# A change to a kernel

A Trainium2 kernel in raw Bass. Each change is traced through the code before it is run; then its result is given, and at the end why.

## The inputs

The reference program's inputs, by name, type and shape:

~~~text
x: float32 [16, 512, 128]
adj: float32 [16, 512, 512]
L0_gnn_weight: float32 [128, 128]
L0_gnn_bias: float32 [128]
L0_ffn_Wr: float32 [128, 8]
L0_ffn_br: float32 [8]
L0_ffn_ln_g: float32 [8, 128]
L0_ffn_ln_b: float32 [8, 128]
L0_ffn_W1: float32 [8, 128, 512]
L0_ffn_b1: float32 [8, 512]
L0_ffn_W2: float32 [8, 512, 128]
L0_ffn_b2: float32 [8, 128]
~~~

## The kernel

This version passes the check below. Parts that the changes do not touch are left out, as marked.

~~~python
import concourse.bass as bass
from concourse import mybir
from contextlib import ExitStack
FP32 = mybir.dt.float32
FP32R = mybir.dt.float32r
BF16 = mybir.dt.bfloat16
I32 = mybir.dt.int32
ALU = mybir.AluOpType
ACT = mybir.ActivationFunctionType
AX = mybir.AxisListType
P = 128
LN_EPS = 1e-5
BIG = 3.0e38
def build(nc, x, adj, gnn_w, gnn_b, wr, br, ln_g, ln_b, w1, b1, w2, b2, out):
    B, N, D = x.shape
    E = wr.shape[1]
    H = w1.shape[2]
    Q = N // P
    HC = H // P
    K = 2
    TOK = B * N
    UNITS = B // 2
    UT = 2 * Q
    J = 4
    TILE = J * P
# ... lines 26 to 30 left out
    BW = HC + 1
    NS = 4
    MAXT = TOK // TILE
    MAGIC = 0x5F3759DF
    ctx = ExitStack()
    with ctx:
        def sb(name, shape, dt=FP32, stack=ctx):
            return stack.enter_context(nc.sbuf_tensor(name, shape, dt))
        def sem(name):
            return ctx.enter_context(nc.semaphore(name))
        sorted_rows = nc.dram_tensor("sorted_rows", [DUMMY + TILE, RW], FP32, kind="Internal").ap()
        result_rows = nc.dram_tensor("result_rows", [TOK * K, D], FP32, kind="Internal").ap()
        ident = sb("ident", [P, P])
        before = sb("before", [P, P], BF16)
        ones = sb("ones", [P, P], BF16)
        ones_row = sb("ones_row", [1, P])
        prefer_low = sb("prefer_low", [P, E])
# ... lines 48 to 52 left out
        br_sb = sb("br_sb", [P, E])
        VR = E * HC + 3 * E
        vecs = sb("vecs", [VR, P])
        vecT = sb("vecT", [P, VR])
# ... lines 57 to 60 left out
        x_all = sb("x_all", [P, B, Q, D])
        w1pack = sb("w1pack", [P, E, 2, H], FP32R)
        w2pack = sb("w2pack", [P, E, 2, HC * D], FP32R)
        bpack = sb("bpack", [P, E, BW])
# ... lines 65 to 68 left out
        def sa(name, shape, dt=FP32):
            return sb(name, shape, dt, part_a)
# ... lines 71 to 73 left out
        gT = [sa(f"gT{g}", [P, N]) for g in range(2)]
        z = [sa(f"z{g}", [P, Q, D]) for g in range(2)]
        zT = [sa(f"zT{g}", [P, N]) for g in range(2)]
        w1raw = [sa(f"w1raw{s}", [P, H]) for s in range(2)]
        w2raw = [sa(f"w2raw{s}", [P, HC, D]) for s in range(2)]
        w1g = sa("w1g", [P, H])
        stats = sa("stats", [P, 2, UT, 6])
        dif, spr, tot, sq, var = (sa(n, [P, 2, UT]) for n in ("dif", "spr", "tot", "sq", "var"))
        arg = sa("arg", [P, 3, UT])
        half_bits = sa("half_bits", [P, 3, UT], I32)
        guess = sa("guess", [P, 3, UT])
        newton_a = sa("newton_a", [P, 3, UT])
# ... lines 86 to 92 stand in the diff
        lg2 = sa("lg2", [P, UT, E])
        top1, top2, gap, key1, key2, e2, den = (
            sa(n, [P, UT]) for n in ("top1", "top2", "gap", "key1", "key2", "e2", "den"))
        eq1, eq2, kk1, kk2, pos = (sa(n, [P, UT, E]) for n in ("eq1", "eq2", "kk1", "kk2", "pos"))
        onehot = sa("onehot", [P, K, UT, E])
        sel = sa("sel", [P, UT, E], BF16)
        place = sa("place", [P, K, UT, E])
        sel_sum = sa("sel_sum", [P, E])
        sel_before = sa("sel_before", [P, E], BF16)
        cnt, nt, one8, t_end, t_start, base_row = (
            sa(n, [1, E]) for n in ("cnt", "nt", "one8", "t_end", "t_start", "base_row"))
        thr = sa("thr", [1, MAXT])
# ... lines 105 to 110 left out
        w1buf = [sb(f"w1buf{s}", [P, 2, H], FP32R) for s in range(2)]
# ... lines 112 to 116 left out
        h = sb("h", [P, HC, TILE])
        h_hi = [sb(f"h_hi{s}", [P, HC, TILE], FP32R) for s in range(2)]
        h_lo = [sb(f"h_lo{s}", [P, HC, TILE], FP32R) for s in range(2)]
        yT = sb("yT", [P, TILE])
        ys = [sb(f"ys{s}", [P, J, D]) for s in range(2)]
        result_row = [sb(f"result_row{s}", [P, J], I32) for s in range(2)]
        y2 = [sb(f"y2_{s}", [P, Q, K * D]) for s in range(NS)]
        fin = [sb(f"fin{s}", [P, Q, D]) for s in range(2)]
        bank = [ctx.enter_context(nc.psum_tensor(f"bank{i}", [P, 512], FP32)) for i in range(8)]
# ... lines 126 to 137 stand in the diff
        psYt = bank[6]
        x_in = [sem(f"x_in{s}") for s in range(2)]
        small_loaded = sem("small_loaded")
        adj_loaded = [sem(f"adj_loaded{g}") for g in range(2)]
        raw_in = [sem(f"raw_in{s}") for s in range(2)]
        pool_const = sem("pool_const")
        dve_const = sem("dve_const")
        vecs_turned = sem("vecs_turned")
        vecT_ready = sem("vecT_ready")
        dummy_written = sem("dummy_written")
        stats_x = sem("stats_x")
        stats_x1 = sem("stats_x1")
        norm = sem("norm")
        z_ready = sem("z_ready")
        xn_ready = sem("xn_ready")
# ... lines 153 to 157 left out
        x1_ready = sem("x1_ready")
        z_turned = sem("z_turned")
        zT_ready = sem("zT_ready")
        l_done = sem("l_done")
        rows_ready = sem("rows_ready")
        route = sem("route")
        exp_ready = sem("exp_ready")
        rank_done = sem("rank_done")
# ... lines 166 to 172 left out
        w1_in = [sem(f"w1_in{s}") for s in range(2)]
# ... lines 174 to 177 left out
        h_done = sem("h_done")
        gelu_done = sem("gelu_done")
        hi_done = sem("hi_done")
        h_split = sem("h_split")
        y_done = sem("y_done")
# ... lines 183 to 191 left out
        NORM = 20
        ROUTE = 24
        POOL_CONST = 7
        DVE_CONST = 12
        def at(u, per, k=0, step=2):
            j, b = u
            return per * b + k if j is None else j * (step * per) + (per * b + k)
        def tat(t, per, k=0):
            return at(t, per, k, NS)
# ... lines 201 to 204 left out
        def unit_slot(u, per):
            j, b = u
            r = per * (b // 2 + 1)
            return r if j is None else j * per + r
        def off(u, d):
            return (u[0], u[1] + d)
        def number(u, step, scale=1, add=0):
            j, b = u
            n = scale * b + add
            return n if j is None else j * (step * scale) + n
        def cut(n, size=1):
            return slice(n, n + size) if isinstance(n, int) else bass.ds(n, size)
        def graph(u, g):
            return cut(number(u, 2, 2, g))
        def real_unit(u):
            return u[0] is not None or 0 <= u[1] < UNITS
        def first(u):
            return u[0] is None and u[1] == 0
        def early(eng, value):
            return value if isinstance(value, int) else eng.snap(eng.to_reg(value))
# ... lines 225 to 242 left out
        def real_tile(t):
            return t[0] is not None or 0 <= t[1] < TILES
# ... lines 245 to 250 left out
        def _(sp):
# ... lines 252 to 297 left out
            def expert_of(t):
                return sp.value_load(tab_e[0:1, cut(number(t, NS))], min_val=0, max_val=E - 1)
            def row_of(t):
                return sp.value_load(tab_row[0:1, cut(number(t, NS))], min_val=0, max_val=DUMMY)
            def load_w(t, e, pack, buf, sems):
                s = t[1] % 2
                sp.dma_start(buf[s][:, :, :].rearrange("p a n -> p (a n)").bitcast(FP32),
                             pack[:, cut(e), :, :].rearrange("p o a n -> p (o a n)").bitcast(FP32)).then_inc(sems[s], 16)
            def load_rows(t, e, row):
                s = t[1] % NS
                sp.dma_start(xt[s][:, :, :].rearrange("p j c -> p (j c)"),
                             sorted_rows[bass.ds(row, TILE), :].rearrange("(p j) c -> p (j c)", j=J)).then_inc(xt_in[s], 16)
                sp.dma_start(bbuf[s][:, :], bpack[:, cut(e), :].rearrange("p o b -> p (o b)")).then_inc(xt_in[s], 16)
            sp.wait_ge(w_lo, 2 * UNITS)
            sp.wait_ge(rows_ready, 9 * UNITS)
            for b in range(2):
                e = expert_of((None, b))
                load_w((None, b), e, w1pack, w1buf, w1_in)
                load_w((None, b), e, w2pack, w2buf, w2_in)
            for u in range(2):
                sp.wait_ge(scattered[u], UNITS // 2 * UT * K * 16)
            sp.wait_ge(dummy_written, 16)
# ... lines 320 to 338 stand in the diff
                    load_w(off(t, 2), e2nd, w2pack, w2buf, w2_in)
            walk_tiles(sp, tile)
            for s in range(2):
                sp.wait_ge(y_scattered[s], (TILES + 1 - s) // 2 * J * 16)
            for s in range(NS):
                sp.dma_start(y2[s][:, :, :], res_g[s]).then_inc(y2_loaded[s], 16)
            with sp.Fori(0, B // NS - 1) as j:
                for s in range(NS):
                    sp.wait_ge(sum2, j * NS + (s + 1))
                    sp.dma_start(y2[s][:, :, :], res_g[bass.ds(j * NS + (s + NS), 1)].rearrange("o p q c -> p (o q) c"))\
                        .then_inc(y2_loaded[s], 16)
        @block.scalar
        def _(act):
            act.dma_start(wg_sb[:, :], gnn_w).then_inc(small_loaded, 16)
            act.dma_start(vecs[0:E * HC, :], b1.rearrange("e (c p) -> (e c) p", p=P)).then_inc(small_loaded, 16)
            for n, v in enumerate((ln_g, ln_b, b2)):
                act.dma_start(vecs[E * HC + n * E:E * HC + (n + 1) * E, :], v).then_inc(small_loaded, 16)
            act.dma_start(bias_row[:, :, :], gnn_b.unsqueeze(0).unsqueeze(0).to_broadcast([1, Q, D])).then_inc(small_loaded, 16)
            act.dma_start(wr_sb[:, :], wr).then_inc(small_loaded, 16)
            act.dma_start(br_sb[:, :], br.partition_broadcast(P)).then_inc(small_loaded, 16)
            def norm_x(u, g):
                p = u[1] % 2
                ready = early(act, at(u, NORM, NORM))
                act.wait_ge(pool_const, 1)
                act.wait_ge(norm, ready)
                if not first(u):
                    used = early(act, at(off(u, -1), 2, g + 1))
                    act.wait_ge(pool_const, 1)
                    act.wait_ge(g_done, used)
# ... lines 368 to 374 stand in the diff
                for r in range(Q):
                    act.wait_ge(adj_turned, at(u, UT, g * Q + r + 1))
                    act.activation(adjT[g][:, r, :], psT[r % 2][:, :], ACT.Copy).then_inc(adjT_ready, 1)
            def copy_gT(u, g):
                if not first(u):
                    act.wait_ge(w_done, at(off(u, -1), 2, g + 1))
                act.wait_ge(g_done, at(u, 2, g + 1))
                act.activation(gT[g][:, :], psG[:, :], ACT.Copy).then_inc(gT_ready, 1)
            def copy_zT(u, g):
# ... lines 384 to 390 stand in the diff
            def weights_hi(u):
                s = u[1] % 2
                e = cut(number(u, 2))
                ready = early(act, unit_slot(u, 32))
                scale = gcol[:, e]
                act.wait_ge(vecT_ready, 1)
                act.wait_ge(raw_in[s], ready)
                if not first(u):
                    used = early(act, at(off(u, -1), 2, 2))
                    act.wait_ge(vecT_ready, 1)
                    act.wait_ge(w_lo, used)
                act.activation(w1g[:, :], w1raw[s][:, :], ACT.Identity, scale=scale).then_inc(w_hi, 1)
                act.activation(w1pack[:, e, 0, :].rearrange("p o h -> p (o h)"), w1raw[s][:, :], ACT.Identity, scale=scale)\
                    .then_inc(w_hi, 1)
                act.activation(w2pack[:, e, 0, :].rearrange("p o h -> p (o h)"),
                               w2raw[s][:, :, :].rearrange("p c d -> p (c d)"), ACT.Copy).then_inc(w_hi, 1)
            def unit(u):
                if real_unit(u):
# ... lines 409 to 431 stand in the diff
                        act.wait_ge(vecT_ready, 1)
# ... lines 433 to 443 stand in the diff
                act.wait_ge(y_done, tat(t, 1, 1))
                act.activation(yT[:, :], psY[:, :], ACT.Identity, bias=bbuf[t[1] % NS][:, HC:HC + 1]).then_inc(yT_ready, 1)
            act.wait_ge(table, 20)
            gelu((None, 0))
            def tile(t):
                if real_tile(off(t, 1)):
                    gelu(off(t, 1))
                copy_yT(t)
            walk_tiles(act, tile)
# ... lines 453 to 463 left out
        def _(pe):
            def turn_adj(u, g):
                pe.wait_ge(adj_loaded[g], at(u, 16, 16))
                for r in range(Q):
                    if not (first(u) and g == 0 and r < 2):
                        pe.wait_ge(adjT_ready, at(u, UT, g * Q + r - 1))
                    for q in range(Q):
                        last = nc.tensor.transpose(psT[r % 2][:, q * P:(q + 1) * P], adj_sb[g][:, q, r * P:(r + 1) * P], ident[:, :])
                    last.then_inc(adj_turned, 1)
            def aggregate(u, g):
# ... lines 474 to 477 left out
                for r in range(Q):
                    last = nc.tensor.matmul(psG[:, :], xn[g][:, r, :], adjT[g][:, r, :], start=(r == 0), stop=(r == Q - 1))
                last.then_inc(g_done, 1)
            def project(u, g):
                if not first(u):
                    pe.wait_ge(x1_ready, at(off(u, -1), 2, g + 1))
                nc.tensor.matmul(psO[g][:, :], ones_row[:, :], bias_row[:, :, :].rearrange("o q d -> o (q d)"), start=True, stop=False)
                pe.wait_ge(gT_ready, at(u, 2, g + 1))
                for q in range(Q):
                    last = nc.tensor.matmul(psO[g][:, q * D:(q + 1) * D], gT[g][:, q * P:(q + 1) * P], wg_sb[:, :],
                                            start=False, stop=(q == Q - 1))
# ... lines 489 to 498 stand in the diff
                if not first(u) and g == 0:
                    pe.wait_ge(route, at(off(u, -1), ROUTE, 2))
                for q in range(Q):
                    last = nc.tensor.matmul(psL[:, g * Q + q, :], zT[g][:, q * P:(q + 1) * P], wr_sb[:, :], start=True, stop=True)
                if g == 1:
                    s = u[1] % 2
                    pe.wait_ge(raw_in[s], unit_slot(u, 32))
                    for c in range(HC):
                        last = nc.tensor.matmul(psB1[:, c:c + 1], w1raw[s][:, c * P:(c + 1) * P], bcol[:, cut(number(u, 2))],
                                                start=True, stop=True)
                last.then_inc(l_done, 1)
            def rank(u):
                pe.wait_ge(route, at(u, ROUTE, 15))
                nc.tensor.matmul(psR[:, :, :], before[:, :], sel[:, :, :], start=True, stop=False)
                nc.tensor.matmul(psR[:, :, :], ones[:, :], sel_before[:, :].unsqueeze(1).to_broadcast([P, UT, E]), start=False, stop=False)
                for t in range(UT - 1):
                    last = nc.tensor.matmul(psR[:, t + 1:UT, :], ones[:, :],
                                            sel[:, t:t + 1, :].to_broadcast([P, UT - 1 - t, E]), start=False, stop=(t == UT - 2))
                last.then_inc(rank_done, 1)
            def unit(u):
                if real_unit(u):
                    aggregate(u, 0)
# ... lines 521 to 538 stand in the diff
            nc.tensor.transpose(psVec, vecs[:, :], ident[0:VR, 0:VR]).then_inc(vecs_turned, 1)
            turn_adj((None, 0), 0)
            pe.wait_ge(vecT_ready, 1)
            walk(pe, unit, 0, UNITS + 2, 2, UNITS - 2)
            pe.wait_ge(route, ROUTE * UNITS)
            nc.tensor.matmul(psCnt, ones[:, :], sel_before[:, :], start=True, stop=True).then_inc(counted, 1)
            def turn_x(t):
                s = t[1] % NS
                pe.wait_ge(xt_in[s], by_slot(t, 32, NS))
                if t[0] is not None or t[1] >= 1:
                    pe.wait_ge(x_split, tat(t, 2))
                for i in range(J):
                    last = nc.tensor.transpose(psX[:, i * P:(i + 1) * P], xt[s][:, i, 0:D], ident[:, :])
# ... lines 552 to 563 left out
            def down(t):
# ... lines 565 to 568 left out
                for c in range(HC):
# ... lines 570 to 573 left out
                    last = nc.tensor.matmul(psY[:, :], lo, h_hi[p][:, c, :], start=False, stop=(c == HC - 1))
                last.then_inc(y_done, 1)
            def turn_y(t):
# ... lines 577 to 579 left out
                for i in range(J):
                    last = nc.tensor.transpose(psYt[:, i * P:(i + 1) * P], yT[:, i * P:(i + 1) * P], ident[:, :])
# ... lines 582 to 597 left out
        def _(dve):
            V = nc.vector
            V.memset(ones[:, :], 1.0).then_inc(dve_const, 1)
            V.memset(ones_row[:, :], 1.0).then_inc(dve_const, 1)
            V.memset(pad_tile[:, :, :], 0.0).then_inc(dve_const, 1)
            dve.wait_ge(dve_const, 3)
            V.memset(pad_tile[:, :, D:D + 1].bitcast(I32), NOWHERE).then_inc(dve_const, 1)
            V.memset(sel_before[:, :], 0.0).then_inc(dve_const, 1)
            V.memset(one8[:, :], 1.0).then_inc(dve_const, 1)
            V.memset(stats[:, :, :, :], 1.0).then_inc(dve_const, 1)
            dve.wait_ge(pool_const, POOL_CONST)
            V.tensor_scalar(region_of[:, :], iota_i[:, 0:E], float(REGION), None, ALU.mult).then_inc(dve_const, 1)
            V.tensor_scalar(prefer_low[:, :], iota_i[:, 0:E], -1.0, float(E), ALU.mult, ALU.add).then_inc(dve_const, 1)
            V.tensor_scalar(thr[:, :], iota_i[0:1, 0:MAXT], float(TILE), None, ALU.mult).then_inc(dve_const, 1)
# ... lines 612 to 723 stand in the diff
                dve.wait_ge(exp_ready, at(u, 1, 1))
                V.tensor_scalar(den[:, :], e2[:, :], 1.0, None, ALU.add).then_inc(route, 1)
                dve.wait_ge(route, r(16))
                V.reciprocal(rows[p][:, :, 0, D + 1], den[:, :]).then_inc(route, 1)
                dve.wait_ge(route, r(17))
                V.tensor_tensor(rows[p][:, :, 1, D + 1], rows[p][:, :, 0, D + 1], e2[:, :], ALU.mult).then_inc(route, 1)
                dve.wait_ge(rank_done, at(u, 1, 1))
                V.tensor_tensor(pos[:, :, :], psR[:, :, :], per_expert(region_of), ALU.add).then_inc(route, 1)
                dve.wait_ge(route, r(19))
                for k in range(K):
                    V.tensor_tensor(place[:, k, :, :], onehot[:, k, :, :], pos[:, :, :], ALU.mult).then_inc(route, 1)
                dve.wait_ge(route, r(21))
                with nc.allow_low_precision(reason="a sum of one whole number below 2^24 and zeros"):
                    V.tensor_reduce(slot[p][:, :, :], place[:, :, :, :], AX.X, ALU.add).then_inc(route, 1)
                V.tensor_reduce(sel_sum[:, :], sel[:, :, :].rearrange("p t e -> p e t"), AX.X, ALU.add).then_inc(route, 1)
                dve.wait_ge(route, r(23))
                V.tensor_tensor(sel_before[:, :], sel_before[:, :], sel_sum[:, :], ALU.add).then_inc(route, 1)
            def weights_lo(u):
                s = u[1] % 2
                e = cut(number(u, 2))
                dve.wait_ge(w_hi, at(u, 3, 3))
                V.tensor_tensor(w1pack[:, e, 1, :].rearrange("p o h -> p (o h)"), w1g[:, :],
                                w1pack[:, e, 0, :].rearrange("p o h -> p (o h)").bitcast(FP32), ALU.subtract).then_inc(w_lo, 1)
# ... lines 747 to 768 stand in the diff
            dve.wait_ge(vecT_ready, 1)
            V.tensor_copy(bpack[:, :, HC], b2col).then_inc(vecT_ready, 1)
            walk(dve, unit, 0, UNITS + 2, 2, UNITS - 2)
            n = [0]
            def step(ins):
                n[0] += 1
                ins.then_inc(table, 1)
                dve.wait_ge(table, n[0])
            te = [1, TILES, E]
            dve.wait_ge(counted, 1)
            step(V.tensor_copy(cnt[:, :], psCnt[0:1, :]))
            step(V.tensor_tensor(base_row[:, :], cnt[:, :], region_of[0:1, :], ALU.add))
# ... lines 781 to 807 left out
            def split_h(t, c):
                p = t[1] % 2
                if c == 0 and (t[0] is not None or t[1] >= 2):
                    dve.wait_ge(y_done, tat(off(t, -1), 1))
                if c < 2:
                    dve.wait_ge(hi_done, tat(t, 2, c + 1))
                else:
                    dve.wait_ge(gelu_done, tat(t, HC, c + 1))
                    V.tensor_copy(h_hi[p][:, c, :], h[:, c, :]).then_inc(h_split, 1)
                    dve.wait_ge(h_split, tat(t, 6, (3, 5)[c - 2]))
                V.tensor_tensor(h_lo[p][:, c, :], h[:, c, :], h_hi[p][:, c, :].bitcast(FP32), ALU.subtract).then_inc(h_split, 1)
            def finish(t):
                s, p = t[1] % NS, t[1] % 2
                if t[0] is not None or t[1] >= 2:
                    dve.wait_ge(y_scattered[p], by_slot(off(t, -2), J * 16, 2))
                V.tensor_copy(result_row[p][:, :], xt[s][:, :, D:D + 1].bitcast(I32).rearrange("p j o -> p (j o)"))\
                    .then_inc(ys_ready, 1)
                dve.wait_ge(y_turned, tat(t, 1, 1))
# ... lines 826 to 842 stand in the diff
                    split_h(off(t, 1), 2)
                    split_h(off(t, 1), 3)
            walk_tiles(dve, tile)
            finish((None, TILES - 1))
            def combine(j, s, g0):
                f = (s + g0) % 2
                xs = x_all[:, cut(s + g0 if j is None else j * NS + (s + g0)), :, :].rearrange("p o q d -> p (o q) d")
                dve.wait_ge(y2_loaded[s], 16 if j is None else j * 16 + 32)
                V.tensor_tensor(xs, xs, y2[s][:, :, 0:D], ALU.add).then_inc(sum1, 1)
                if j is not None or s >= 2:
                    dve.wait_ge(stored[f], s // 2 * 16 if j is None else j * 32 + (s // 2 + 2) * 16)
                dve.wait_ge(sum1, s + 1 if j is None else j * NS + (NS + s + 1))
                V.tensor_tensor(fin[f][:, :, :], xs, y2[s][:, :, D:2 * D], ALU.add).then_inc(sum2, 1)
# ... lines 856 to 861 left out
        def _(pool):
# ... lines 863 to 893 left out
            def send(t):
                p = t[1] % 2
                both_in = early(pool, tat(t, 2, 2))
# ... lines 897 to 921 left out
~~~

## The check

Each version is built for the chip and then run in the instruction-level simulator with its race detector on. The run must end, and the outputs must be finite and agree with the reference within bounds. A version can fail by a data race, a semaphore race, a deadlock, NaN or inf, wrong values, a read of memory that it has not written, or a refusal by the build. The simulator fills memory that was never written with NaN and refuses most reads of bytes that still belong to an earlier tile.

## Change 1, to the kernel above

~~~diff
--- before.py
+++ after.py
@@ -86,7 +86,7 @@
         newton_b = sa("newton_b", [P, 3, UT])
         rstd = [sa(f"rstd{u}", [P, 3, UT]) for u in range(2)]
         mean2 = [sa(f"mean2_{u}", [P, UT]) for u in range(2)]
-        shift1 = [sa(f"shift1_{u}", [P, UT]) for u in range(2)]
+        shift = [sa(f"shift{u}", [P, 2, UT]) for u in range(2)]
         rows = [sa(f"rows{u}", [P, UT, K, RW]) for u in range(2)]
         slot = [sa(f"slot{u}", [P, K, UT], I32) for u in range(2)]
         lg = sa("lg", [P, UT, E])
@@ -126,12 +126,12 @@
         psT = [bank[0], bank[1]]
         psG = bank[2]
         psO = [bank[3], bank[4]]
-        psZ = bank[5]
+        psZ = [bank[5], psG]
         psL = bank[6][:, 0:UT * E].rearrange("p (t e) -> p t e", e=E)
         psB1 = bank[6][:, UT * E:UT * E + HC]
-        psVec = bank[6][:, 384:384 + VR]
         psR = bank[7][:, 0:UT * E].rearrange("p (t e) -> p t e", e=E)
         psCnt = bank[7][:, UT * E:UT * E + E]
+        psVec = bank[6][:, 384:384 + VR]
         psH = [bank[c] for c in range(HC)]
         psX = bank[4]
         psY = bank[5]
@@ -320,19 +320,19 @@
             sp.wait_ge(pads_written, 16 * E)
             for b in range(3):
                 load_rows((None, b), expert_of((None, b)), row_of((None, b)))
+            e = expert_of((None, 2))
+            sp.wait_ge(h_done, HC)
+            load_w((None, 2), e, w1pack, w1buf, w1_in)
             def tile(t):
-                if real_tile(off(t, 2)):
-                    e2nd = expert_of(off(t, 2))
                 if real_tile(off(t, 3)):
                     e3rd, row = expert_of(off(t, 3)), row_of(off(t, 3))
-                if real_tile(off(t, 2)):
-                    sp.wait_ge(h_done, tat(t, HC, HC))
-                    load_w(off(t, 2), e2nd, w1pack, w1buf, w1_in)
-                if real_tile(off(t, 3)):
+                    sp.wait_ge(h_done, tat(t, HC, 2 * HC))
+                    load_w(off(t, 3), e3rd, w1pack, w1buf, w1_in)
                     if t[0] is not None or t[1] >= 1:
                         sp.wait_ge(ys_ready, tat(off(t, -1), 2, 2))
                     load_rows(off(t, 3), e3rd, row)
                 if real_tile(off(t, 2)):
+                    e2nd = expert_of(off(t, 2))
                     used_w2 = early(sp, tat(t, 1, 1))
                     sp.wait_ge(table, 20)
                     sp.wait_ge(y_done, used_w2)
@@ -368,7 +368,20 @@
                 for q in range(Q):
                     t = g * Q + q
                     act.activation(xn[g][:, q, :], x_all[:, graph(u, g), q, :].rearrange("p o d -> p (o d)"), ACT.Identity,
-                                   bias=shift1[p][:, t:t + 1], scale=rstd[p][:, 1, t:t + 1]).then_inc(xn_ready, 1)
+                                   bias=shift[p][:, 1, t:t + 1], scale=rstd[p][:, 1, t:t + 1]).then_inc(xn_ready, 1)
+            def norm_z(u):
+                p = u[1] % 2
+                ready = early(act, at(off(u, 2), NORM, NORM))
+                act.wait_ge(pool_const, 1)
+                act.wait_ge(norm, ready)
+                if not first(u):
+                    used = early(act, at(off(u, -1), 2, 2))
+                    act.wait_ge(pool_const, 1)
+                    act.wait_ge(z_turned, used)
+                for t in range(UT):
+                    g, q = divmod(t, Q)
+                    act.activation(z[g][:, q, :], x_all[:, graph(u, g), q, :].rearrange("p o d -> p (o d)"), ACT.Identity,
+                                   bias=shift[p][:, 0, t:t + 1], scale=rstd[p][:, 0, t:t + 1]).then_inc(z_ready, 1)
             def copy_adjT(u, g):
                 if not first(u):
                     act.wait_ge(g_done, at(off(u, -1), 2, g + 1))
@@ -384,7 +397,7 @@
                 if not first(u):
                     act.wait_ge(l_done, at(off(u, -1), 2, g + 1))
                 act.wait_ge(z_turned, at(u, 2, g + 1))
-                act.activation(zT[g][:, :], psZ[:, :], ACT.Copy).then_inc(zT_ready, 1)
+                act.activation(zT[g][:, :], psZ[g][:, :], ACT.Copy).then_inc(zT_ready, 1)
             def exp_gap(u):
                 act.wait_ge(route, at(u, ROUTE, 10))
                 act.activation(e2[:, :], gap[:, :], ACT.Exp).then_inc(exp_ready, 1)
@@ -409,23 +422,28 @@
                     copy_gT(u, 0)
                     copy_adjT(u, 1)
                     weights_hi(u)
+                if real_unit(off(u, -2)):
+                    exp_gap(off(u, -2))
+                if real_unit(off(u, -1)):
+                    norm_z(off(u, -1))
+                if real_unit(u):
                     copy_gT(u, 1)
                 if real_unit(off(u, 1)):
+                    copy_adjT(off(u, 1), 0)
                     norm_x(off(u, 1), 0)
-                    norm_x(off(u, 1), 1)
                 if real_unit(off(u, -1)):
                     copy_zT(off(u, -1), 0)
                     copy_zT(off(u, -1), 1)
                 if real_unit(off(u, 1)):
-                    copy_adjT(off(u, 1), 0)
-                if real_unit(off(u, -2)):
-                    exp_gap(off(u, -2))
+                    norm_x(off(u, 1), 1)
             norm_x((None, 0), 0)
             norm_x((None, 0), 1)
             copy_adjT((None, 0), 0)
             walk(act, unit, 0, UNITS + 2, 2, UNITS - 2)
             def gelu(t):
                 s, p = t[1] % NS, t[1] % 2
+                if t[0] is not None or t[1] >= 2:
+                    act.wait_ge(y_done, tat(off(t, -1), 1))
                 for c in range(HC):
                     if t[0] is not None or t[1] >= 1:
                         used = early(act, tat(off(t, -1), 6, (1, 2, 4, 6)[c]))
@@ -433,11 +451,9 @@
                         act.wait_ge(h_split, used)
                     act.wait_ge(h_done, tat(t, HC, c + 1))
                     act.activation(h[:, c, :], psH[c][:, :], ACT.Gelu, bias=bbuf[s][:, c:c + 1]).then_inc(gelu_done, 1)
-                    if c < 2:
-                        if t[0] is not None or t[1] >= 2:
-                            act.wait_ge(y_done, tat(off(t, -1), 1))
-                        act.wait_ge(gelu_done, tat(t, HC, c + 1))
-                        act.activation(h_hi[p][:, c, :], h[:, c, :], ACT.Copy).then_inc(hi_done, 1)
+                    if 1 <= c <= 2:
+                        act.wait_ge(gelu_done, tat(t, HC, c))
+                        act.activation(h_hi[p][:, c - 1, :], h[:, c - 1, :], ACT.Copy).then_inc(hi_done, 1)
             def copy_yT(t):
                 if t[0] is not None or t[1] >= 1:
                     act.wait_ge(y_turned, tat(t, 1))
@@ -489,10 +505,10 @@
                 last.then_inc(w_done, 1)
             def turn_z(u, g):
                 pe.wait_ge(z_ready, at(u, UT, Q * (g + 1)))
-                if not (first(u) and g == 0):
-                    pe.wait_ge(zT_ready, at(u, 2, g))
+                if not first(u):
+                    pe.wait_ge(zT_ready, at(off(u, -1), 2, g + 1))
                 for q in range(Q):
-                    last = nc.tensor.transpose(psZ[:, q * P:(q + 1) * P], z[g][:, q, :], ident[:, :])
+                    last = nc.tensor.transpose(psZ[g][:, q * P:(q + 1) * P], z[g][:, q, :], ident[:, :])
                 last.then_inc(z_turned, 1)
             def logits(u, g):
                 pe.wait_ge(zT_ready, at(u, 2, g + 1))
@@ -521,18 +537,17 @@
                     turn_adj(u, 1)
                     project(u, 0)
                     aggregate(u, 1)
-                if real_unit(off(u, -1)):
-                    turn_z(off(u, -1), 0)
-                    turn_z(off(u, -1), 1)
+                if real_unit(off(u, -2)):
+                    rank(off(u, -2))
                 if real_unit(off(u, 1)):
                     turn_adj(off(u, 1), 0)
                 if real_unit(u):
                     project(u, 1)
                 if real_unit(off(u, -1)):
+                    turn_z(off(u, -1), 0)
+                    turn_z(off(u, -1), 1)
                     logits(off(u, -1), 0)
                     logits(off(u, -1), 1)
-                if real_unit(off(u, -2)):
-                    rank(off(u, -2))
             pe.wait_ge(pool_const, POOL_CONST)
             pe.wait_ge(dve_const, 4)
             pe.wait_ge(small_loaded, SMALL)
@@ -612,112 +627,145 @@
             V.tensor_copy(tnum[:, :], iota_i[0:1, 0:TILES]).then_inc(dve_const, 1)
             V.tensor_scalar(tnum8[:, :], iota_i[0:1, 0:TILES], float(TILE), float(-DUMMY), ALU.mult, ALU.add).then_inc(dve_const, 1)
             dve.wait_ge(dve_const, DVE_CONST)
-            def norms(n):
+            def stats_of_x(n):
                 p = n[1] % 2
-                late = off(n, -2)
-                if real_unit(n):
-                    dve.wait_ge(x_in[p], unit_slot(n, 16))
-                    if n[0] is not None or n[1] >= 1:
-                        seen = early(dve, at(off(n, -1), NORM, NORM))
-                        dve.wait_ge(dve_const, DVE_CONST)
-                        dve.wait_ge(norm, seen)
-                    for t in range(UT):
-                        V.bn_stats(stats[:, 1, t, :], x_all[:, graph(n, t // Q), t % Q, :].rearrange("p o d -> p (o d)"))\
-                            .then_inc(stats_x, 1)
-                if real_unit(late):
-                    both_in = early(dve, at(late, 2, 2))
+                dve.wait_ge(x_in[p], unit_slot(n, 16))
+                if n[0] is not None or n[1] >= 1:
+                    seen = early(dve, at(off(n, -1), NORM, NORM))
                     dve.wait_ge(dve_const, DVE_CONST)
-                    dve.wait_ge(x1_ready, both_in)
-                    for t in range(UT):
-                        V.bn_stats(stats[:, 0, t, :], x_all[:, graph(late, t // Q), t % Q, :].rearrange("p o d -> p (o d)"))\
-                            .then_inc(stats_x1, 1)
-                    dve.wait_ge(stats_x1, at(late, UT, UT))
-                if real_unit(n):
-                    dve.wait_ge(stats_x, at(n, UT, UT))
+                    dve.wait_ge(norm, seen)
+                for t in range(UT):
+                    V.bn_stats(stats[:, 1, t, :], x_all[:, graph(n, t // Q), t % Q, :].rearrange("p o d -> p (o d)"))\
+                        .then_inc(stats_x, 1)
+            def stats_of_x1(u):
+                both_in = early(dve, at(u, 2, 2))
+                dve.wait_ge(dve_const, DVE_CONST)
+                dve.wait_ge(x1_ready, both_in)
+                for t in range(UT):
+                    V.bn_stats(stats[:, 0, t, :], x_all[:, graph(u, t // Q), t % Q, :].rearrange("p o d -> p (o d)"))\
+                        .then_inc(stats_x1, 1)
+            def per_tile(ap):
+                return ap[:, :].unsqueeze(2).to_broadcast([P, UT, E])
+            def per_expert(ap):
+                return ap[:, :].unsqueeze(1).to_broadcast([P, UT, E])
+            def norms_and_choice(n, norms, choice):
+                p = n[1] % 2
+                u = off(n, -3)
                 r = lambda k: at(n, NORM, k)
-                V.tensor_tensor(dif[:, :, :], stats[:, :, :, 1], stats[:, :, :, 4], ALU.subtract).then_inc(norm, 1)
-                V.tensor_tensor(spr[:, :, :], stats[:, :, :, 2], stats[:, :, :, 5], ALU.add).then_inc(norm, 1)
-                V.tensor_tensor(tot[:, :, :], stats[:, :, :, 1], stats[:, :, :, 4], ALU.add).then_inc(norm, 1)
-                dve.wait_ge(norm, r(1))
-                V.scalar_tensor_tensor(sq[:, :, :], dif[:, :, :], 0.25, dif[:, :, :], ALU.mult, ALU.mult).then_inc(norm, 1)
-                dve.wait_ge(norm, r(4))
-                V.scalar_tensor_tensor(var[:, :, :], spr[:, :, :], 1.0 / D, sq[:, :, :], ALU.mult, ALU.add).then_inc(norm, 1)
-                dve.wait_ge(norm, r(5))
-                V.tensor_scalar(arg[:, 0:2, :], var[:, :, :], LN_EPS, None, ALU.add).then_inc(norm, 1)
-                dve.wait_ge(norm, r(6))
-                V.scalar_tensor_tensor(arg[:, 2, :], arg[:, 0, :], LN_EPS, var[:, 0, :], ALU.mult, ALU.add).then_inc(norm, 1)
-                dve.wait_ge(norm, r(7))
-                V.tensor_scalar(half_bits[:, :, :], arg[:, :, :].bitcast(I32), 1, None, ALU.logical_shift_right).then_inc(norm, 1)
-                dve.wait_ge(norm, r(8))
-                V.tensor_scalar(guess[:, :, :].bitcast(I32), half_bits[:, :, :], -1.0, float(MAGIC), ALU.mult, ALU.add).then_inc(norm, 1)
-                for k in range(3):
-                    dve.wait_ge(norm, r(9 + 3 * k))
+                c = lambda k: at(u, ROUTE, k)
+                if norms:
+                    if real_unit(off(n, -2)):
+                        dve.wait_ge(stats_x1, at(off(n, -2), UT, UT))
+                    if real_unit(n):
+                        dve.wait_ge(stats_x, at(n, UT, UT))
+                    V.tensor_tensor(dif[:, :, :], stats[:, :, :, 1], stats[:, :, :, 4], ALU.subtract).then_inc(norm, 1)
+                    V.tensor_tensor(spr[:, :, :], stats[:, :, :, 2], stats[:, :, :, 5], ALU.add).then_inc(norm, 1)
+                    V.tensor_tensor(tot[:, :, :], stats[:, :, :, 1], stats[:, :, :, 4], ALU.add).then_inc(norm, 1)
+                if choice:
+                    e = cut(number(u, 2))
+                    dve.wait_ge(l_done, at(u, 2, 2))
+                    V.tensor_tensor(lg[:, :, :], psL[:, :, :], per_expert(br_sb), ALU.add).then_inc(route, 1)
+                    V.tensor_tensor(bpack[:, e, 0:HC].rearrange("p o c -> p (o c)"), psB1,
+                                    vecT[:, cut(number(u, 2, HC), HC)], ALU.add).then_inc(route, 1)
+                if norms:
+                    dve.wait_ge(norm, r(1))
+                    V.scalar_tensor_tensor(sq[:, :, :], dif[:, :, :], 0.25, dif[:, :, :], ALU.mult, ALU.mult).then_inc(norm, 1)
+                if choice:
+                    dve.wait_ge(route, c(1))
+                    V.tensor_reduce(top1[:, :], lg[:, :, :], AX.X, ALU.max).then_inc(route, 1)
+                if norms:
+                    dve.wait_ge(norm, r(4))
+                    V.scalar_tensor_tensor(var[:, :, :], spr[:, :, :], 1.0 / D, sq[:, :, :], ALU.mult, ALU.add).then_inc(norm, 1)
+                if choice:
+                    dve.wait_ge(route, c(3))
+                    V.tensor_tensor(eq1[:, :, :], lg[:, :, :], per_tile(top1), ALU.is_equal).then_inc(route, 1)
+                if norms:
+                    dve.wait_ge(norm, r(5))
+                    V.tensor_scalar(arg[:, 0:2, :], var[:, :, :], LN_EPS, None, ALU.add).then_inc(norm, 1)
+                if choice:
+                    dve.wait_ge(route, c(4))
+                    V.tensor_tensor(kk1[:, :, :], eq1[:, :, :], per_expert(prefer_low), ALU.mult).then_inc(route, 1)
+                if norms:
+                    dve.wait_ge(norm, r(6))
+                    V.scalar_tensor_tensor(arg[:, 2, :], arg[:, 0, :], LN_EPS, var[:, 0, :], ALU.mult, ALU.add).then_inc(norm, 1)
+                if choice:
+                    dve.wait_ge(route, c(5))
+                    V.tensor_reduce(key1[:, :], kk1[:, :, :], AX.X, ALU.max).then_inc(route, 1)
+                if norms:
+                    dve.wait_ge(norm, r(7))
+                    V.tensor_scalar(half_bits[:, :, :], arg[:, :, :].bitcast(I32), 1, None, ALU.logical_shift_right).then_inc(norm, 1)
+                if choice:
+                    dve.wait_ge(route, c(6))
+                    V.tensor_tensor(onehot[:, 0, :, :], kk1[:, :, :], per_tile(key1), ALU.is_equal).then_inc(route, 1)
+                if norms:
+                    dve.wait_ge(norm, r(8))
+                    V.tensor_scalar(guess[:, :, :].bitcast(I32), half_bits[:, :, :], -1.0, float(MAGIC), ALU.mult, ALU.add).then_inc(norm, 1)
+                if choice:
+                    dve.wait_ge(route, c(7))
+                    V.scalar_tensor_tensor(lg2[:, :, :], onehot[:, 0, :, :], -BIG, lg[:, :, :], ALU.mult, ALU.add).then_inc(route, 1)
+                if norms:
+                    dve.wait_ge(norm, r(9))
                     V.tensor_tensor(newton_a[:, :, :], arg[:, :, :], guess[:, :, :], ALU.mult).then_inc(norm, 1)
-                    dve.wait_ge(norm, r(10 + 3 * k))
+                if choice:
+                    dve.wait_ge(route, c(8))
+                    V.tensor_reduce(top2[:, :], lg2[:, :, :], AX.X, ALU.max).then_inc(route, 1)
+                if norms:
+                    dve.wait_ge(norm, r(10))
                     V.scalar_tensor_tensor(newton_b[:, :, :], newton_a[:, :, :], -0.5, guess[:, :, :], ALU.mult, ALU.mult).then_inc(norm, 1)
-                    dve.wait_ge(norm, r(11 + 3 * k))
-                    to = rstd[p] if k == 2 else guess
-                    V.scalar_tensor_tensor(to[:, :, :], newton_b[:, :, :], 1.5, guess[:, :, :], ALU.add, ALU.mult).then_inc(norm, 1)
-                V.tensor_scalar(mean2[p][:, :], tot[:, 0, :], 0.5, None, ALU.mult).then_inc(norm, 1)
-                dve.wait_ge(norm, r(18))
-                V.scalar_tensor_tensor(shift1[p][:, :], tot[:, 1, :], -0.5, rstd[p][:, 1, :], ALU.mult, ALU.mult).then_inc(norm, 1)
+                if choice:
+                    dve.wait_ge(route, c(9))
+                    V.tensor_tensor(gap[:, :], top2[:, :], top1[:, :], ALU.subtract).then_inc(route, 1)
+                    V.tensor_tensor(eq2[:, :, :], lg2[:, :, :], per_tile(top2), ALU.is_equal).then_inc(route, 1)
+                if norms:
+                    dve.wait_ge(norm, r(11))
+                    V.scalar_tensor_tensor(guess[:, :, :], newton_b[:, :, :], 1.5, guess[:, :, :], ALU.add, ALU.mult).then_inc(norm, 1)
+                if choice:
+                    dve.wait_ge(route, c(11))
+                    V.tensor_tensor(kk2[:, :, :], eq2[:, :, :], per_expert(prefer_low), ALU.mult).then_inc(route, 1)
+                if norms:
+                    dve.wait_ge(norm, r(12))
+                    V.tensor_tensor(newton_a[:, :, :], arg[:, :, :], guess[:, :, :], ALU.mult).then_inc(norm, 1)
+                if choice:
+                    dve.wait_ge(route, c(12))
+                    V.tensor_reduce(key2[:, :], kk2[:, :, :], AX.X, ALU.max).then_inc(route, 1)
+                if norms:
+                    dve.wait_ge(norm, r(13))
+                    V.scalar_tensor_tensor(newton_b[:, :, :], newton_a[:, :, :], -0.5, guess[:, :, :], ALU.mult, ALU.mult).then_inc(norm, 1)
+                if choice:
+                    dve.wait_ge(route, c(13))
+                    V.tensor_tensor(onehot[:, 1, :, :], kk2[:, :, :], per_tile(key2), ALU.is_equal).then_inc(route, 1)
+                if norms:
+                    dve.wait_ge(norm, r(14))
+                    V.scalar_tensor_tensor(guess[:, :, :], newton_b[:, :, :], 1.5, guess[:, :, :], ALU.add, ALU.mult).then_inc(norm, 1)
+                if choice:
+                    dve.wait_ge(route, c(14))
+                    V.tensor_tensor(sel[:, :, :], onehot[:, 0, :, :], onehot[:, 1, :, :], ALU.add).then_inc(route, 1)
+                if norms:
+                    dve.wait_ge(norm, r(15))
+                    V.tensor_tensor(newton_a[:, :, :], arg[:, :, :], guess[:, :, :], ALU.mult).then_inc(norm, 1)
+                if norms:
+                    dve.wait_ge(norm, r(16))
+                    V.scalar_tensor_tensor(newton_b[:, :, :], newton_a[:, :, :], -0.5, guess[:, :, :], ALU.mult, ALU.mult).then_inc(norm, 1)
+                if norms:
+                    dve.wait_ge(norm, r(17))
+                    V.scalar_tensor_tensor(rstd[p][:, :, :], newton_b[:, :, :], 1.5, guess[:, :, :], ALU.add, ALU.mult).then_inc(norm, 1)
+                if norms:
+                    V.tensor_scalar(mean2[p][:, :], tot[:, 0, :], 0.5, None, ALU.mult).then_inc(norm, 1)
+                    dve.wait_ge(norm, r(18))
+                    V.scalar_tensor_tensor(shift[p][:, :, :], tot[:, :, :], -0.5, rstd[p][:, 0:2, :], ALU.mult, ALU.mult).then_inc(norm, 1)
             def residual(u, g):
                 dve.wait_ge(w_done, at(u, 2, g + 1))
                 xs = x_all[:, graph(u, g), :, :].rearrange("p o q d -> p (o q d)")
                 V.tensor_tensor(xs, psO[g][:, :], xs, ALU.add).then_inc(x1_ready, 1)
-            def make_z(u):
+            def make_rows(u):
                 p = u[1] % 2
                 dve.wait_ge(norm, at(off(u, 2), NORM, NORM - 1))
-                if not first(u):
-                    dve.wait_ge(z_turned, at(off(u, -1), 2, 2))
-                for t in range(UT):
-                    g, q = divmod(t, Q)
-                    V.tensor_scalar(z[g][:, q, :], x_all[:, graph(u, g), q, :].rearrange("p o d -> p (o d)"),
-                                    mean2[p][:, t:t + 1], rstd[p][:, 0, t:t + 1], ALU.subtract, ALU.mult).then_inc(z_ready, 1)
-            def make_rows(u):
-                p = u[1] % 2
                 dve.wait_ge(rows_free, at(u, 1, 1))
                 for t in range(UT):
                     V.tensor_scalar(rows[p][:, t, :, 0:D], x_all[:, graph(u, t // Q), t % Q, :].to_broadcast([P, K, D]),
                                     mean2[p][:, t:t + 1], rstd[p][:, 2, t:t + 1], ALU.subtract, ALU.mult).then_inc(rows_ready, 1)
                 idx = rows[p][:, :, :, D:D + 1].bitcast(I32)
                 V.tensor_scalar(idx, idx, 4.0 * N * K, None, ALU.add).then_inc(rows_ready, 1)
-            def per_tile(ap):
-                return ap[:, :].unsqueeze(2).to_broadcast([P, UT, E])
-            def per_expert(ap):
-                return ap[:, :].unsqueeze(1).to_broadcast([P, UT, E])
-            def choose(u):
-                r = lambda k: at(u, ROUTE, k)
-                e = cut(number(u, 2))
-                dve.wait_ge(l_done, at(u, 2, 2))
-                V.tensor_tensor(lg[:, :, :], psL[:, :, :], per_expert(br_sb), ALU.add).then_inc(route, 1)
-                V.tensor_tensor(bpack[:, e, 0:HC].rearrange("p o c -> p (o c)"), psB1,
-                                vecT[:, cut(number(u, 2, HC), HC)], ALU.add).then_inc(route, 1)
-                dve.wait_ge(route, r(1))
-                V.tensor_reduce(top1[:, :], lg[:, :, :], AX.X, ALU.max).then_inc(route, 1)
-                dve.wait_ge(route, r(3))
-                V.tensor_tensor(eq1[:, :, :], lg[:, :, :], per_tile(top1), ALU.is_equal).then_inc(route, 1)
-                dve.wait_ge(route, r(4))
-                V.tensor_tensor(kk1[:, :, :], eq1[:, :, :], per_expert(prefer_low), ALU.mult).then_inc(route, 1)
-                dve.wait_ge(route, r(5))
-                V.tensor_reduce(key1[:, :], kk1[:, :, :], AX.X, ALU.max).then_inc(route, 1)
-                dve.wait_ge(route, r(6))
-                V.tensor_tensor(onehot[:, 0, :, :], kk1[:, :, :], per_tile(key1), ALU.is_equal).then_inc(route, 1)
-                dve.wait_ge(route, r(7))
-                V.scalar_tensor_tensor(lg2[:, :, :], onehot[:, 0, :, :], -BIG, lg[:, :, :], ALU.mult, ALU.add).then_inc(route, 1)
-                dve.wait_ge(route, r(8))
-                V.tensor_reduce(top2[:, :], lg2[:, :, :], AX.X, ALU.max).then_inc(route, 1)
-                dve.wait_ge(route, r(9))
-                V.tensor_tensor(gap[:, :], top2[:, :], top1[:, :], ALU.subtract).then_inc(route, 1)
-                V.tensor_tensor(eq2[:, :, :], lg2[:, :, :], per_tile(top2), ALU.is_equal).then_inc(route, 1)
-                dve.wait_ge(route, r(11))
-                V.tensor_tensor(kk2[:, :, :], eq2[:, :, :], per_expert(prefer_low), ALU.mult).then_inc(route, 1)
-                dve.wait_ge(route, r(12))
-                V.tensor_reduce(key2[:, :], kk2[:, :, :], AX.X, ALU.max).then_inc(route, 1)
-                dve.wait_ge(route, r(13))
-                V.tensor_tensor(onehot[:, 1, :, :], kk2[:, :, :], per_tile(key2), ALU.is_equal).then_inc(route, 1)
-                dve.wait_ge(route, r(14))
-                V.tensor_tensor(sel[:, :, :], onehot[:, 0, :, :], onehot[:, 1, :, :], ALU.add).then_inc(route, 1)
             def assign(u):
                 p = u[1] % 2
                 r = lambda k: at(u, ROUTE, k)
@@ -747,22 +795,22 @@
                 V.tensor_tensor(w2pack[:, e, 1, :].rearrange("p o h -> p (o h)"), w2raw[s][:, :, :].rearrange("p c d -> p (c d)"),
                                 w2pack[:, e, 0, :].rearrange("p o h -> p (o h)").bitcast(FP32), ALU.subtract).then_inc(w_lo, 1)
             def unit(u):
+                if real_unit(off(u, 1)):
+                    stats_of_x(off(u, 1))
                 if real_unit(off(u, -1)):
                     residual(off(u, -1), 1)
-                if u[0] is not None or u[1] <= UNITS:
-                    norms(off(u, 1))
-                if real_unit(off(u, -1)):
-                    make_z(off(u, -1))
+                    stats_of_x1(off(u, -1))
+                norms_and_choice(off(u, 1), u[0] is not None or u[1] <= UNITS, real_unit(off(u, -2)))
                 if real_unit(off(u, -2)):
-                    choose(off(u, -2))
+                    make_rows(off(u, -2))
                 if real_unit(u):
                     residual(u, 0)
                 if real_unit(off(u, -2)):
-                    make_rows(off(u, -2))
                     assign(off(u, -2))
                 if real_unit(u):
                     weights_lo(u)
-            norms((None, 0))
+            stats_of_x((None, 0))
+            norms_and_choice((None, 0), True, False)
             dve.wait_ge(small_loaded, SMALL)
             dve.wait_ge(vecs_turned, 1)
             V.tensor_copy(vecT[:, :], psVec).then_inc(vecT_ready, 1)
@@ -826,17 +874,17 @@
                 V.tensor_tensor(ys[p][:, :, :], psYt[:, :].rearrange("p (j d) -> p j d", j=J),
                                 xt[s][:, :, D + 1:D + 2].to_broadcast([P, J, D]), ALU.mult).then_inc(ys_ready, 1)
             split_x((None, 0))
-            for c in range(2):
-                split_h((None, 0), c)
+            split_h((None, 0), 0)
             split_x((None, 1))
-            for c in range(2, HC):
+            for c in range(1, HC):
                 split_h((None, 0), c)
             def tile(t):
                 if real_tile(off(t, 1)):
                     split_h(off(t, 1), 0)
-                    split_h(off(t, 1), 1)
                 if real_tile(off(t, 2)):
                     split_x(off(t, 2))
+                if real_tile(off(t, 1)):
+                    split_h(off(t, 1), 1)
                 if t[0] is not None or t[1] >= 1:
                     finish(off(t, -1))
                 if real_tile(off(t, 1)):
~~~

### Trace

1. The hunks, in order.
- `shift1` [P, UT] becomes `shift` [P, 2, UT].
- `psZ` becomes `[bank[5], psG]`, so `psZ[1]` is bank 2. `psVec` only moves a line.
- SP: the `w1buf` load runs one tile further ahead (`h_done`, `w1_in`).
- ScalarE: `norm_x` reads `shift[p][:, 1]`. A new `norm_z` writes `z` (`norm`, `z_turned`, `z_ready`). `copy_zT` reads `psZ[g]`. `unit` is reordered. `gelu` moves its `y_done` wait and delays the `h_hi` copies by one chunk.
- TensorE: `turn_z` writes `psZ[g]` with a changed `zT_ready` wait. `rank` and `turn_z` move in `unit`.
- VectorE: `norms` and `choose` are interleaved, `make_z` is removed, `make_rows` gains the `norm` wait, `unit` is reordered, and `split_h(…, 1)` moves after `split_x`.

2. Counts. `norm`: 3 (`dif`, `spr`, `tot`) + 6 (`sq`, `var`, two `arg`, `half_bits`, `guess`) + 9 Newton + 2 = 20 = `NORM`. `rstd` is increment 18, which `r(18)` awaits before `shift`. `route`: 15 in the choice part and 9 in `assign` (`den` is 16, `sel_before` is 24) = `ROUTE`. Both constants hold. Operand shapes of the `shift` op are [P, 2, UT] on all three sides.

3. Bank 2, the orders. Write U = 2 units of `g_done` per unit. In trip u TensorE issues `aggregate(u,0)`, `turn_adj(u,1)`, `project(u,0)`, `aggregate(u,1)`, `rank(u-2)`, `turn_adj(u+1,0)`, `project(u,1)`, `turn_z(u-1,0)`, `turn_z(u-1,1)`, `logits(u-1,0)`, `logits(u-1,1)`. ScalarE issues `copy_gT(u,0)`, `copy_adjT(u,1)`, `weights_hi(u)`, `exp_gap(u-2)`, `norm_z(u-1)`, `copy_gT(u,1)`, `copy_adjT(u+1,0)`, `norm_x(u+1,0)`, `copy_zT(u-1,0)`, `copy_zT(u-1,1)`, `norm_x(u+1,1)`.

4. Can `turn_z(u-1,1)` overwrite bank 2 before `copy_gT(u,1)` has read it? `project(u,1)` stands in front and holds `pe.wait_ge(gT_ready, at(u, 2, g + 1))`. For u=1, g=1 that is `gT_ready >= 4`, the increment of `copy_gT(1,1)` itself. The transposes are issued after that wait. In trip UNITS no `aggregate` exists, and the last `project` waited in the trip before. That wait closes it.

5. Can `aggregate(u+1,0)` overwrite bank 2 before `copy_zT(u-1,1)` has read it? `logits(u-1,1)` precedes it with `pe.wait_ge(zT_ready, at(u, 2, g + 1))`, which is 2 for unit 0 and is raised by `copy_zT(0,1)` on completion. `start=(r == 0)` clears the written-bits for the new group. The order also covers `turn_z(u-1,1)` against its own next overwrite: `zT_ready >= 2(u-1)+2`. The waits inside `aggregate` (lines 474 to 477) are left out.

6. `shift` and `rstd`, first writes. `norm_z(u)` waits `norm >= at(off(u,2), NORM, NORM)`, which is 60 for u=0: call n=2, whose row 0 comes from `stats_of_x1(0)`. Parity of n=2 equals parity of u=0, and `tot[:, 0]` there is the x1 sum. The value −0.5·tot·rstd is the same as subtracting `mean2` and scaling. Call n = UNITS+1 is made in trip UNITS (`u[1] <= UNITS`), so the last `norm_z` is served.

7. Can call n=u+4 overwrite `shift[p]` while `norm_z(u)` reads it? That call is in VectorE trip u+3. In trip u+2 the choice of unit u waits `l_done >= at(u,2,2)`, behind `logits`, `copy_zT`, `turn_z` and `z_ready >= 8(u+1)` with UT = 8. Row 1 is read by `norm_x(n,g)`; call n+2 comes after `residual(n,1)` waits `w_done`, which follows `aggregate(n,1)`, whose `xn_ready` wait is unprinted and unchanged. `norm_z` overwriting `z` waits `z_turned >= at(off(u,-1),2,2)`, the wait `make_z` carried. `x_all` is ordered through `x1_ready` → `stats_x1` → `norm`.

8. `stats[:, 0]` overwrite. `stats_of_x1(u-1)` in trip u follows `stats_of_x(u+1)`, which waits `norm >= 20(u+1)`. In trips UNITS−1 and UNITS `stats_of_x` is absent. Trip UNITS−1: the readers are `dif`, `spr`, `tot` of call n=UNITS−1, and `r(4)` inside that call already awaited them. The question ends there.

9. Same-engine chains in the interleave. `spr` and `tot` are increments 2 and 3, covered by `r(4)`. `gap` is 10 and `eq2` is 11, covered by `c(11)`. `mean2` for `make_rows(u-2)` is awaited at `at(off(u,2), NORM, NORM-1)`. `mean2[p]` is rewritten by call n=u+2 in trip u+1. The reads of `make_rows(u-2)` raise only `rows_ready`. In between, `assign(u-2)` waits on `route` for later VectorE instructions, as far as `r(23)`. The Trainium skill, PSUM page, states that the VectorE queue is strict FIFO, so a later completion there bounds the earlier read.

10. Bank 6 and bank 7. `logits(u,0)` waits `route >= at(off(u,-1), ROUTE, 2)`, after both readers of `psL` and `psB1`. `rank(u)` waits `route >= 24u+15`, which exceeds the `pos` read of unit u−1 at 24(u−1)+19. `sel_before` (increment 24 of u−1) is covered by the same value. `sel` is rewritten after `assign(u-1)` waited on `rank_done`. `e2` is rewritten after `route >= 24u+10`, past its readers at 16 and 18 of u−1.

11. Deadlock, trip u=2. VectorE: `residual(1,1)` needs `project(1,1)` of TensorE trip 1. The choice of unit 0 needs `logits(0,1)` of trip 1, which needs `norm_z(0)` in ScalarE trip 1, which needs call n=2 in VectorE trip 1: earlier. ScalarE `exp_gap(0)` needs `route >= 10` and `norm_z(1)` needs `norm >= 80`; both come from this call, which needs nothing of trip 2 on other engines. TensorE `rank(0)` needs `route >= 15`, same call. `weights_hi(2)` needs `weights_lo(1)` of trip 1. `project(2,1)` needs `x1_ready >= 4`, raised by `residual(1,1)`. `x1_ready` still rises in the order (0,0), (0,1), (1,0). `adjT_ready` and `adj_turned` keep their orders. No cycle shows. The waits in the GpSimd block that raise `rows_free` are left out.

12. SP weights. Tile 2's `w1buf[0]` load waits `h_done >= HC`, all of tile 0. In `tile(t)` the load for t+3 into slot (t+3)%2 waits `tat(t, HC, 2*HC)`: for t=0 that is 8, the end of tile 1, the previous user of slot 1. For the last trip, t = TILES−4 loads tile TILES−1. Each slot has one DMA in flight on `w1_in[s]`. Does `h_done` of tile t+1 need a later SP action? Its rows were issued in trip t−2 and its `w1` in trip t−2 or the prologue. It also needs `turn_x`, `split_x` and earlier `gelu`, none behind SP trip t. TensorE's tile order (lines 582 onward) is left out; a `down(t)` in front needs `w2` from SP trip t−2, already issued.

13. `gelu`. For tile t+1 `y_done >= tat(off(t,-1),1)` now leads the function and covers both `h_hi[p]` writes. `hi_done` still rises twice per tile, chunk 0 then chunk 1, each after `gelu_done >= tat(t,HC,c)`. The next tile's writes to `h[:, c]` wait `h_split` at (1, 2, 4, 6), whose order is unchanged, and `h_split` 1 follows `hi_done` 1. `split_x(t+2)` now precedes `split_h(t+1,1)`; it needs `turn_x(t+2)`, which waits only on `xt_in` and `x_split`. ScalarE's `gelu(t+1)` needs only `h_split` of tile t. `psX` is bank 4, outside `psH` at HC = 4.

14. Weighing. No certain fault was found. The riskiest new access is the transpose into bank 2 through `psZ[1]`, closed by the `gT_ready` wait in `project(u,1)` and the `zT_ready` wait in `logits`. Next come the reuse of `mean2[p]` and the unseen TensorE tile order. The forecast is a pass, with a data race as the likeliest alternative.

Verdict before the run: it passes the check (chance of passing: 77 in 100).

### Result

The version passed the check.

## Why change 1 passed

A near version failed with a data race:

~~~text
PsumBankConflict: PSUM bank conflict (core 0): PE WRITE(bank6) and the earlier DVE READ(bank6) both use PSUM bank 6, partitions 0-31, and nothing orders them: the earlier instruction is DVE instruction #179 and engine PE is only synchronized with DVE instructions through #165.
Prior Instruction I-4143 : DVE TensorTensor wait:S[rank_done]>=R[DVE_tmp_4060] out=[dt.float32@pos_set:[[64, 128], [1, 64]]] in=[dt.float32@bank6_set+128:[[512, 128], [1, 64]], dt.float32@region_of_set:[[8, 128], [0, 8], [1, 8]]] op=AluOpType.add  update:S[route]++1
[cut]
~~~

From that version to this one:

~~~diff
--- before.py
+++ after.py
@@ -127,9 +127,9 @@
         psG = bank[2]
         psO = [bank[3], bank[4]]
-        psZ = [bank[5], bank[7]]
+        psZ = [bank[5], psG]
         psL = bank[6][:, 0:UT * E].rearrange("p (t e) -> p t e", e=E)
         psB1 = bank[6][:, UT * E:UT * E + HC]
-        psR = bank[6][:, 128:128 + UT * E].rearrange("p (t e) -> p t e", e=E)
-        psCnt = bank[6][:, 256:256 + E]
+        psR = bank[7][:, 0:UT * E].rearrange("p (t e) -> p t e", e=E)
+        psCnt = bank[7][:, UT * E:UT * E + E]
         psVec = bank[6][:, 384:384 + VR]
         psH = [bank[c] for c in range(HC)]
~~~

The tightest spot is PSUM bank sharing after `turn_z` was given a second bank and `rank` moved up. The deciding rule is from the Trainium skill, PSUM: two engines on one bank and quadrant collide even at different columns, so ordering must be per bank.

The near version put `psZ[1]` in `bank[7]` and moved `psR` to `bank[6][:, 128:...]`, beside `psL`. The message names the VectorE read of `bank6_set+128` into `pos`, which raises `route` count 19 of its unit. The TensorE write is not named in the printed part; in the unit loop only `rank` and `logits` write bank 6, and `rank` waits past the earlier read, which leaves `logits`. In trip u, `logits(off(u, -1), 0)` waits on `route` only through `pe.wait_ge(route, at(off(u, -1), ROUTE, 2))`, which is count 2 of unit u−2, and `rank(off(u, -2))` in front of it waited for count 15, so the `pos` read of unit u−2 at count 19 is unordered.

Here `psR` stays in `bank[7]`, as in the original kernel. Its next writer, `rank`, waits `at(u, ROUTE, 15)`, that is 24u+15, past the earlier read at 24(u−1)+19. In the unit loop bank 6 keeps only readers that count 2 covers.

`psZ[1]` shares `psG` instead. `project(u, 1)` waits `gT_ready` before the transposes, and `logits` waits `zT_ready` before the next `aggregate`. A chip run: not run.

The trace in hindsight. Steps 4, 5 and 10 decided it: bank 2 is ordered both ways, and banks 6 and 7 keep their readers covered. One sentence of step 13 is false as written: `gelu(t+1)` does not need only `h_split` of tile t, since it also waits on `y_done` and on `h_done` of tile t+1.

Steps 5, 7, 11 and 12 rested on left-out lines: the waits in `aggregate`, the `rows_free` increments and TensorE's tile order. Step 7 assumed UT = 8, and steps 12 and 13 assumed HC = 4; the 64-column `pos` in the message and the four `h_split` values agree with them. The run settles, for the simulator only, the doubts about `mean2[p]` reuse and a deadlock in the tile phase.

To carry over. When a PSUM tile gains a second bank or moves, list every tile of each bank touched and check that each TensorE write waits for the last read of any tile in that bank, not only of its own columns.
